# A change to a kernel

A Trainium2 kernel in Tile. Each change is traced through the code before it is run; then its result is given, and at the end why.

## The reference

~~~python
import numpy as np
import jax
import jax.numpy as jnp
def _softmax(x, axis=-1):
    return jax.nn.softmax(x, axis=axis)
def _gelu(x):
    return jax.nn.gelu(x, approximate=True)
def _silu(x):
    return jax.nn.silu(x)
def _sigmoid(x):
    return jax.nn.sigmoid(x)
def _layernorm(x, axis=-1, eps=1e-05):
    m = jnp.mean(x, axis=axis, keepdims=True)
    v = jnp.var(x, axis=axis, keepdims=True)
    return (x - m) / jnp.sqrt(v + eps)
def _scatter_add(tgt, idx, src, axis=0):
    return tgt.at[idx].add(src)
def _segment_sum(src, seg, n):
    return jax.ops.segment_sum(src, seg, n)
kernel_name = 'mk_sandwich_d1_jaxref_r4_343e3b'
def setup_inputs(seed: int=0):
    np.random.seed(seed)
    _w = jnp.asarray
    def _L0_attn_setup():
        import jax, jax.numpy as jnp
        import numpy as np
        H = 16
        G = 4
        THETA = 10000.0
        def _rope(x, cos, sin):
            x0 = x[..., ::2]
            x1 = x[..., 1::2]
            r0 = x0 * cos - x1 * sin
            r1 = x0 * sin + x1 * cos
            return jnp.stack([r0, r1], axis=-1).reshape(x.shape)
        key = jax.random.key(seed)
        ks = jax.random.split(key, 5)
        B, S, D = (2, 512, 256)
        return {'x': jax.random.normal(ks[0], (B, S, D), jnp.float32), 'Wq': jax.random.normal(ks[1], (D, D), jnp.float32) * 0.02, 'Wk': jax.random.normal(ks[2], (D, D // G), jnp.float32) * 0.02, 'Wv': jax.random.normal(ks[3], (D, D // G), jnp.float32) * 0.02, 'Wo': jax.random.normal(ks[4], (D, D), jnp.float32) * 0.02}
    _L0_attn_in = _L0_attn_setup()
    def _L0_ffn_setup():
        import jax, jax.numpy as jnp
        import numpy as np
        THRESH_FACTOR = 0.7
        def ternary_quantize(w):
            delta = THRESH_FACTOR * jnp.mean(jnp.abs(w))
            return jnp.where(w > delta, 1.0, jnp.where(w < -delta, -1.0, 0.0)).astype(w.dtype)
        key = jax.random.key(seed)
        k1, k2, k3 = jax.random.split(key, 3)
        B, S, D_IN, D_OUT = (8, 1024, 256, 256)
        inp = {'input': jax.random.normal(k1, (B, S, D_IN), dtype=jnp.float32), 'weight': jax.random.normal(k2, (D_OUT, D_IN), dtype=jnp.float32) * (1.0 / np.sqrt(D_IN)), 'alpha': jnp.ones((1,), dtype=jnp.float32), 'bias': jax.random.normal(k3, (D_OUT,), dtype=jnp.float32) * (1.0 / np.sqrt(D_IN))}
        return inp
    _L0_ffn_in = _L0_ffn_setup()
    _d = {'L0_attn_x': _L0_attn_in['x'], 'L0_attn_Wq': _L0_attn_in['Wq'], 'L0_attn_Wk': _L0_attn_in['Wk'], 'L0_attn_Wv': _L0_attn_in['Wv'], 'L0_attn_Wo': _L0_attn_in['Wo'], 'L0_ffn_weight': _L0_ffn_in['weight'], 'L0_ffn_alpha': _L0_ffn_in['alpha'], 'L0_ffn_bias': _L0_ffn_in['bias']}
    _x0 = _d['L0_attn_x']
    _d['L0_attn_x'] = jax.random.normal(jax.random.fold_in(jax.random.key(seed), 1), (8, 1024, 256), dtype=_x0.dtype)
    del _x0
    return _d
def reference(L0_attn_x, L0_attn_Wq, L0_attn_Wk, L0_attn_Wv, L0_attn_Wo, L0_ffn_weight, L0_ffn_alpha, L0_ffn_bias):
    def _L0_attn_ref(x, Wq, Wk, Wv, Wo):
        import jax, jax.numpy as jnp
        import numpy as np
        H = 16
        G = 4
        THETA = 10000.0
        def _rope(x, cos, sin):
            x0 = x[..., ::2]
            x1 = x[..., 1::2]
            r0 = x0 * cos - x1 * sin
            r1 = x0 * sin + x1 * cos
            return jnp.stack([r0, r1], axis=-1).reshape(x.shape)
        B, S, D = x.shape
        hd = D // H
        Hkv = H // G
        q = x @ Wq
        k = x @ Wk
        v = x @ Wv
        k = jnp.repeat(k.reshape(B, S, Hkv, hd), G, axis=2)
        v = jnp.repeat(v.reshape(B, S, Hkv, hd), G, axis=2)
        inv = 1.0 / THETA ** (jnp.arange(0, D, 2, dtype=jnp.float32) / D)
        ang = jnp.arange(S, dtype=jnp.float32)[:, None] * inv[None, :]
        q = _rope(q, jnp.cos(ang)[None], jnp.sin(ang)[None])
        angk = ang[:, :hd // 2]
        k = _rope(k, jnp.cos(angk)[None, :, None, :], jnp.sin(angk)[None, :, None, :])
        q = q.reshape(B, S, H, hd).transpose(0, 2, 1, 3)
        k = k.transpose(0, 2, 1, 3)
        v = v.transpose(0, 2, 1, 3)
        scores = jnp.einsum('bhqd,bhkd->bhqk', q, k) / jnp.sqrt(jnp.float32(D))
        p = jax.nn.softmax(scores, axis=-1)
        o = jnp.einsum('bhqk,bhkd->bhqd', p, v)
        o = o.transpose(0, 2, 1, 3).reshape(B, S, D)
        return o @ Wo
    def _L0_ffn_ref(input, weight, alpha, bias):
        import jax, jax.numpy as jnp
        import numpy as np
        THRESH_FACTOR = 0.7
        def ternary_quantize(w):
            delta = THRESH_FACTOR * jnp.mean(jnp.abs(w))
            return jnp.where(w > delta, 1.0, jnp.where(w < -delta, -1.0, 0.0)).astype(w.dtype)
        w_ternary = ternary_quantize(weight)
        w_eff = w_ternary * alpha
        out = jnp.einsum('bsd,od->bso', input, w_eff) + bias
        return out
    x = L0_attn_x
    x = x + _layernorm(_L0_attn_ref(_layernorm(x, axis=-1), L0_attn_Wq, L0_attn_Wk, L0_attn_Wv, L0_attn_Wo), axis=-1)
    x = x + _layernorm(_L0_ffn_ref(_layernorm(x, axis=-1), L0_ffn_weight, L0_ffn_alpha, L0_ffn_bias), axis=-1)
    return x
_drawn_inputs = setup_inputs
def setup_inputs(seed=0):
    import zlib
    import numpy as np
    out = dict(_drawn_inputs(seed))
    spreads = {}
    factors = {'L0_attn_Wq': 3.738, 'L0_attn_Wk': 3.697, 'L0_ffn_bias': 8.0}
    for name, (base, spread) in spreads.items():
        noise = np.random.default_rng([zlib.crc32(name.encode()), seed]).standard_normal(out[name].shape)
        drawn = base * np.exp(spread * noise) if base else spread * noise
        out[name] = jnp.asarray(drawn.astype(out[name].dtype))
    for name, factor in factors.items():
        out[name] = (out[name] * factor).astype(out[name].dtype)
    return out
~~~

## The kernel

This version passes the check below. Parts that the changes do not touch are left out, as marked.

~~~python
from contextlib import ExitStack
import concourse.bass as bass
import concourse.tile as tile
from concourse import mybir
from concourse.masks import make_identity
from concourse._compat import with_exitstack
F32 = mybir.dt.float32
F32R = mybir.dt.float32r
AF = mybir.ActivationFunctionType
ALU = mybir.AluOpType
AX = mybir.AxisListType
PSUM = bass.MemoryType.PSUM
DRAM = bass.MemoryType.DRAM
P = 128
H = 16
HKV = 4
G = H // HKV
HD = 16
UT = 4
UQ = UT * P
# ... lines 21 to 23 left out
def kernel_body(
    ctx: ExitStack,
# ... lines 26 to 40 left out
    out: bass.AP,
):
    nc = tc.nc
    B, S, D = x.shape
    DK = HKV * HD
    ROT = D + DK
    QKV = ROT + DK
    ND = D // P
    NK = S // P
    UPB = S // UQ
    NU = B * UPB
    NROW = 3 * HD
    SPU = G * NK
    NSTEP = NU * SPU
    LEAD, START = 13, 10
    const = ctx.enter_context(tc.tile_pool(name="const", bufs=1))
    xp = ctx.enter_context(tc.tile_pool(name="xp", bufs=2))
# ... lines 58 to 69 stand in the diff
        t = xp.tile([P, UT, D], F32, tag=tag, name=f"{tag}_{u}", bufs=bufs)
        src = x[b, half * UQ : (half + 1) * UQ, :].rearrange("(t p) d -> p t d", p=P)
        for ts in (slice(0, 2), slice(2, 4)) if u == 0 else (slice(0, 4),):
            nc.sync.dma_start(out=t[:, ts, :], in_=src[:, ts, :])
        return t
    x_sb = {0: load_x(0, "x", 2)}
    ident = const.tile([P, P], F32, name="ident")
    make_identity(nc, ident)
    mhalf = const.tile([P, 2], F32, name="mhalf")
    nc.gpsimd.memset(mhalf, -0.5)
    fill = const.tile([32, 2, P], F32, name="fill")
    for i, value in enumerate((0.0, -1.0)):
        nc.gpsimd.memset(fill[:, i, :], value)
    ident_r = const.tile([P, P], F32R, name="ident_r")
    nc.scalar.copy(ident_r, ident)
    wqkv = tailp.tile([P, ND, QKV], F32, tag="hl0", name="wqkv")
    for src, lo, n in ((w_q, 0, D), (w_k, D, DK), (w_v, ROT, DK)):
        nc.sync.dma_start(
            out=wqkv[:, :, lo : lo + n], in_=src.rearrange("(c p) n -> p c n", p=P)
        )
    cos_q_sb, sin_q_sb = (const.tile([P, S], F32, name=f"{n}_q_sb") for n in ("cos", "sin"))
    cos_k_sb = const.tile([P, NK, DK // 2], F32, name="cos_k_sb")
    sin_k_sb = const.tile([P, NK, DK], F32, name="sin_k_sb")
    nc.sync.dma_start(out=cos_k_sb, in_=cos_k)
    nc.sync.dma_start(out=sin_k_sb, in_=sin_k)
    fill_d = dram.tile([2, 32 * P], F32, tag="fill", name="fill_d", bufs=1)
    for half in range(UPB):
        tok = slice(half * UQ, (half + 1) * UQ)
        nc.sync.dma_start(out=cos_q_sb[:, tok], in_=cos_q[:, tok])
        nc.sync.dma_start(out=sin_q_sb[:, tok], in_=sin_q[:, tok])
        if half == 0:
# ... lines 101 to 105 left out
    bias_bc = const.tile([P, D], F32, name="bias_bc")
# ... lines 107 to 110 left out
    for i in range(2):
        q_st.append(const.tile([P, G, 2, UQ], F32R, name=f"q_st{i}"))
    for i in range(3):
        k_st.append(const.tile([P, 2, S], F32R, name=f"k_st{i}"))
        v_aug.append(const.tile([P, NK, HKV, 32], F32, name=f"v_aug{i}"))
    def fill_rows(st, value, lo, n):
        flat = "p c t -> p (c t)" if len(st.shape) == 3 else "p j c t -> p (j c t)"
        for a in range(2):
            dst = st[64 * a + lo : 64 * a + lo + n].bitcast(F32).rearrange(flat)
# ... lines 120 to 127 left out
    def split_hi(eng, hi, src):
        if eng is nc.gpsimd:
            eng.tensor_scalar(hi, src, 1.0, 0.0, ALU.mult, ALU.add)
        else:
            nc.scalar.copy(hi, src)
    def split_lo(eng, lo, src, hi):
        eng.tensor_tensor(lo, src, hi.bitcast(F32), ALU.subtract)
    def split(eng, hi, lo, src, hi_eng=None):
        split_hi(hi_eng or eng, hi, src)
        split_lo(eng, lo, src, hi)
    def parts_of(w, name):
        return [const.tile(list(w.shape), F32R, name=name + l) for l in "hl"]
    def by_pairs(w):
        return w[:, :, :D].rearrange("p c (m e) -> p c e m", e=2)
    def by_place(w):
        return w[:, :, :D].rearrange("p c (e m) -> p c e m", e=2)
    spare = [1]
# ... lines 145 to 151 stand in the diff
    ffn = {}
    def measure():
        ffn["ones"] = work.tile([P, P], F32, tag="qt", name="ones", bufs=1)
        nc.gpsimd.memset(ffn["ones"], 1.0)
        ffn["w"] = tailp.tile([P, ND, D], F32, tag="a0", name="fw")
        nc.sync.dma_start(out=ffn["w"], in_=ffn_w.rearrange("(c p) d -> p c d", p=P))
    def add_up():
        part = ffn["part"] = small.tile([P, 1], F32, tag="part", name="part")
        nc.vector.tensor_reduce(part, ffn["w"], AX.XY, ALU.add, apply_absolute_value=True)
    def threshold():
        tot = psum([P, 1], "tot")
        nc.tensor.matmul(tot, ffn["ones"], ffn["part"], start=True, stop=True)
        delta = ffn["delta"] = small.tile([P, 2], F32, tag="delta", name="delta")
        for i, sign in enumerate((1.0, -1.0)):
            nc.scalar.mul(delta[:, i : i + 1], tot, sign / (D * D))
    def ternarize():
        fw, delta = ffn["w"], ffn["delta"]
        nc.gpsimd.tensor_scalar(delta, delta, THRESH_FACTOR, 0.0, ALU.mult, ALU.add)
        up = ffn["up"] = tailp.tile([P, ND, D], F32, tag="a1", name="up")
        down = tailp.tile([P, ND, D], F32, tag="x10", name="down")
# ... lines 172 to 174 left out
    def transpose_ternary():
        pt = psum([P, ND, D], "pt_w")
# ... lines 177 to 182 left out
    def ln_stats(src):
        n = src.shape[1]
        mv = small.tile([P, 2, 2], F32, tag="mv", name="mv")[:, :n]
        st = small.tile([P, 2, 6], F32, tag="bnst", name="bnst")
# ... lines 187 to 190 left out
        sc = small.tile([P, 2, 2], F32, tag="lnsc", name="lnsc")[:, :, :n]
        nc.gpsimd.tensor_scalar(sc[:, 1, :], mv[:, :, 1], EPS, 1.0, ALU.add, ALU.mult)
        nc.gpsimd.tensor_tensor(sc[:, 1, :], sc[:, 1, :], mhalf[:, :n], ALU.pow)
        nc.gpsimd.tensor_scalar(sc[:, 0, :], mv[:, :, 0], -1.0, 0.0, ALU.mult, ALU.add)
        return mv, sc
    def ln_apply(eng, dst, src, stats):
        mv, sc = stats
        for t in range(src.shape[1]):
            if eng is nc.scalar:
                eng.activation(dst[:, t, :], src[:, t, :], AF.Identity, bias=sc[:, 0, t : t + 1])
                eng.mul(dst[:, t, :], dst[:, t, :], sc[:, 1, t : t + 1])
                continue
            eng.tensor_scalar(
                dst[:, t, :],
                src[:, t, :],
                sc[:, 0, t : t + 1] if eng is nc.gpsimd else mv[:, t, 0:1],
                sc[:, 1, t : t + 1],
                ALU.add if eng is nc.gpsimd else ALU.subtract,
                ALU.mult,
            )
    def transposed(src, tag, name, copy=nc.scalar.copy):
# ... lines 212 to 217 left out
        dst = work.tile([P, ND, 2 * P], F32R, tag=tag, name=name, bufs=2 if tag[0] == "x" else 1)
# ... lines 219 to 221 left out
    def chunk(part, c):
        return part[c] if isinstance(part, list) else part[:, c]
    def product(out, left, right, terms=TERMS):
        steps = [(i, j, c) for i, j in terms for c in range(ND)]
        for k, (i, j, c) in enumerate(steps):
            nc.tensor.matmul(
                out,
                chunk(left[i], c),
# ... lines 230 to 233 left out
    def columns(parts, lo, n=P):
        return [part[:, :, lo : lo + n] for part in parts]
# ... lines 236 to 241 left out
    class Project:
        def __init__(self, u, eng):
            self.u, self.eng = u, eng
            self.b, self.half = divmod(u, UPB)
            self.xt, self.sc, self.hl = {}, {}, {}
            self.q_rot = None
            if u not in (1, 2):
                xn = qkp.tile([P, UT, D], F32, tag="xn", name=f"xn_{u}", bufs=2)
                xs = qkp.tile([P, 2, UT, D], F32R, tag="hl", name=f"xs_{u}")
                self.xn = [xn[:, 2 * p : 2 * p + 2, :] for p in range(2)]
                self.xs = [[xs[:, l, 2 * p : 2 * p + 2, :] for l in range(2)] for p in range(2)]
            else:
                self.xn = [
                    tailp.tile([P, 2, D], F32, tag=f"xn{p}", name=f"xn_{u}_{p}") for p in range(2)
                ]
                self.xs = [
                    [ep.tile([P, 2, D], F32R, tag="e", name=f"xs_{u}_{p}_{l}") for l in range(2)]
                    for p in range(2)
                ]
        def stats(self, p):
            self.sc[p] = ln_stats(x_sb[self.u][:, 2 * p : 2 * p + 2, :])
        def norm(self, p, eng=None):
            src = x_sb[self.u][:, 2 * p : 2 * p + 2, :]
            ln_apply(eng or self.eng, self.xn[p], src, self.sc[p])
        def hi(self, p, eng=None):
            split_hi(eng or self.eng, self.xs[p][0], self.xn[p])
        def lo(self, p, eng=None):
            split_lo(eng or self.eng, self.xs[p][1], self.xn[p], self.xs[p][0])
        def begin(self, p):
# ... lines 271 to 273 left out
            self.lo(p)
        def x(self, p, l):
            self.xt[p, l] = transposed(self.xs[p][l], f"xt{l}", f"xt{l}_{self.u}_{p}")
        def kv(self, p):
            if p == 0:
                self.pkv = psum([P, UQ], f"pkv_{self.u}")
            xt = [self.xt[p, l] for l in range(2)]
            product(self.pkv[:, self.tokens(p)], columns(wqkv_s, D, 2 * DK), xt)
            if p == 1:
                self.kv_t = qkp.tile([P, UQ], F32, tag="kv_t", name=f"kv_t_{self.u}")
                nc.scalar.copy(self.kv_t, self.pkv)
        def v(self):
            lo = 0 if self.u < 2 else DK
            pt = psum([P, UT, P], f"ptv_{self.u}")
            for t in range(UT):
                src = self.kv_t[lo:, t * P : (t + 1) * P]
                nc.tensor.transpose(pt[:, t, lo:], src, ident[lo:, lo:])
            if lo == 0:
                self.k_rot = qkp.tile([P, UT, DK], F32, tag="k_rot", name=f"k_rot_{self.u}")
# ... lines 293 to 295 left out
            nc.scalar.copy(
                v_aug[self.b % 3][:, self.half * UT : (self.half + 1) * UT, :, 0:HD],
                pt[:, :, DK:].rearrange("p t (r d) -> p t r d", d=HD),
            )
        def rotate_k(self):
            eng, ts = self.eng, slice(self.half * UT, (self.half + 1) * UT)
            rot = self.k_rot
            t2 = work.tile([P, UT, DK], F32, tag="t2k", name=f"t2k_{self.u}", bufs=1)
# ... lines 304 to 308 left out
            cos = cos_k_sb[:, ts].unsqueeze(3).to_broadcast([P, UT, DK // 2, 2])
            eng.tensor_tensor(pairs, pairs, cos, ALU.mult)
            eng.tensor_tensor(rot, rot, t2, ALU.add)
        def split_k(self):
            self.k_parts = qkp.tile([P, UT, 2, DK], F32R, tag="k_parts", name=f"ks_{self.u}")
            hi, lo = (self.k_parts[:, :, l] for l in range(2))
            split(self.eng, hi, lo, self.k_rot, nc.scalar)
        def k(self):
            pt = psum([P, UQ], f"ptk_{self.u}", F32R)
            for t in range(UT):
# ... lines 319 to 323 left out
            self.hl["k"] = ep.tile([P, UQ], F32R, tag="e", name=f"hlk_{self.u}")
            nc.scalar.copy(self.hl["k"], pt.bitcast(F32))
        def kv_and_dram(self):
# ... lines 327 to 329 left out
            d_k = dram.tile([DK, UQ], F32, tag="d_k", name=f"d_k_{u}")
# ... lines 331 to 335 left out
        def kt(self):
            rotate(
                self.eng, self.k_rot, cos_kt_sb[:, self.half], sin_kt_sb[:, self.half],
                work.tile([P, 2, P], F32, tag="t2k", name=f"t2k_{self.u}", bufs=1),
# ... lines 340 to 342 left out
            dk = self.dk = dram.tile([2, DK, UQ], F32, tag="dk", name=f"dk_{self.u}")
# ... lines 344 to 348 left out
        def q_product(self, p):
            if self.q_rot is None:
                self.q_rot = qkp.tile([P, 2, UQ], F32, tag="xn", name=f"q_rot_{self.u}", bufs=2)
            pq = psum([P, 2, 2 * P], f"pq_{self.u}_{p}")
# ... lines 353 to 357 left out
        def rotate_q(self, p, eng=None):
            eng = eng or self.eng
            ts = slice(self.half * UQ + 2 * p * P, self.half * UQ + 2 * (p + 1) * P)
            rot = self.q_rot[:, :, self.tokens(p)]
            t2 = work.tile([P, 2, 2 * P], F32, tag="t2", name=f"t2_{self.u}_{p}", bufs=1)
            rotate(eng, rot, cos_q_sb[:, ts], sin_q_sb[:, ts], t2)
        def split_q(self, p, parts=(0, 1), eng=None, hi_eng=None):
            if "q" not in self.hl:
                self.hl["q"] = qkp.tile([P, 2, 2, UQ], F32R, tag="hl", name=f"hlq_{self.u}")
            eng, src = eng or self.eng, self.q_rot[:, :, self.tokens(p)]
            hi, lo = (self.hl["q"][:, l, :, self.tokens(p)] for l in range(2))
            if 0 in parts:
                split_hi(hi_eng or eng, hi, src)
            if 1 in parts:
                split_lo(eng, lo, src, hi)
# ... lines 373 to 376 left out
        def q_to_dram(self):
            dq[self.u] = dram.tile([2, D, UQ], F32, tag="dq", name=f"dq_{self.u}")
# ... lines 379 to 383 left out
        def stack_keys(self):
            keys = slice(self.half * UQ, (self.half + 1) * UQ)
# ... lines 386 to 392 left out
    def row_pickers():
        sel = q_st[1].rearrange("p j c t -> p (j c t)")[:, : 4 * G * P]
        nc.vector.memset(sel.bitcast(F32), 0.0)
        sel = sel.rearrange("p (l e j x) -> p l e j x", l=2, e=2, j=G)
        selk = tailp.tile([P, 2, P], F32R, tag="hl1", name="selk")
        nc.vector.memset(selk.bitcast(F32), 0.0)
        half = small.tile([P, P // 2], F32, tag="half", name="half", bufs=1)
        nc.vector.tensor_tensor(half, ident[:, : P // 2], ident[:, P // 2 :], ALU.add)
        eye = half.rearrange("p (a j d) -> p j a d", a=2, j=G)
# ... lines 402 to 411 left out
        nc.vector.tensor_reduce(shift, rows, AX.XY, ALU.add)
        nc.vector.tensor_scalar(shift, shift, -1.0, None, ALU.mult)
        low = const.tile([8 * UT, 1], F32, name="low")
        rows = ident[: 8 * UT, : 8 * UT].rearrange("p (a l x) -> p a l x", a=2, l=2)[:, :, 1]
        nc.vector.tensor_reduce(low, rows, AX.XY, ALU.add)
        nc.vector.tensor_scalar(low, low, -1.0, None, ALU.mult)
        return sel, selk, shift, low
    class PickRows:
        def __init__(self, sels):
            self.sel, self.selk, self.shift = sels[:3]
        def k(self, u, r):
            ps = psum([P, UQ], f"pk_{u}_{r}")
            nc.tensor.matmul(ps, self.selk[:, r], projects[u].hl["k"], start=True, stop=True)
            nc.scalar.activation(
                k_st[0][:, r, u * UQ : (u + 1) * UQ], ps, AF.Identity, bias=self.shift
            )
        def q(self, j, c, p=None):
            tok = slice(0, UQ) if p is None else slice(2 * p * P, 2 * (p + 1) * P)
            ps = psum([P, UQ], f"pqs_{j}_{c}")[:, tok]
# ... lines 431 to 439 left out
            copy = nc.vector.tensor_copy if j == p == 0 else nc.scalar.copy
            copy(q_st[0][:, j, c, tok], ps)
    def stack_queries(u):
        for a in range(2):
            for band, l in enumerate((0, 1, 0)):
                row = 64 * a + HD * band
                nc.sync.dma_start(
                    out=q_st[u % 2][row : row + HD].bitcast(F32),
                    in_=dq[u][l].rearrange("(a j c d) t -> a d j c t", c=ND, a=2, j=G)[a],
                )
        fill_rows(q_st[u % 2], 0, NROW, 64 - NROW if u == 1 else 2)
    mx = {}
    def block_queries(i, r2=slice(None)):
        u, j = divmod(i, G)
        if u < NU - 1:
            return q_st[u % 2][:, j, r2, :]
# ... lines 456 to 508 stand in the diff
        nc.vector.tensor_reduce(m, halves, AX.X, ALU.max)
    def shift_rows(i):
        m = mhl.pop(i)
        pm = psum([8 * UT, P], f"pm_{i}")
        nc.tensor.transpose(pm, m.rearrange("p a l x -> p (a l x)"), ident)
        mh = work.tile([8 * UT, P], F32R, tag="mh", name=f"mh_{i}")
        nc.scalar.copy(mh, pm)
        mhl[i] = pm, mh
    def shift_low(i):
        pm, mh = mhl.pop(i)
        ml = work.tile([8 * UT, P], F32R, tag="ml", name=f"ml_{i}")
        nc.vector.scalar_tensor_tensor(ml, mh.bitcast(F32), sels[3], pm, ALU.mult, ALU.add)
        n = 4 * UT
        for a in range(2):
            row = 64 * a + NROW
            dst = block_queries(i)[row : row + 2].bitcast(F32)
            if len(dst.shape) == 4:
                dst = dst.rearrange("l j c t -> l (j c) t")
            shifts[i] = nc.sync.dma_start(out=dst, in_=ml[n * a : n * a + n, :].bitcast(F32)).ins
    es, av_ps, av_sb, d_av = {}, {}, {}, {}
    def exp_scores(n, r2, a, sc):
        i, kt = divmod(n, NK)
        queries = block_queries(i, r2)
        rows = slice(64 * a, 64 * a + 64)
        nc.tensor.matmul(
            sc if len(queries.shape) == 2 else sc.rearrange("p (j t) -> p j t", j=G),
            k_st[(i // G // UPB) % 3][rows, r2, kt * P : (kt + 1) * P],
            queries[rows],
# ... lines 537 to 558 stand in the diff
            av_ps[0] = ps_av.tile([P, UQ], F32, tag="av", name=f"av_{i}")
        for kt in range(first // UQ, (end - 1) // UQ + 1):
            lo, hi = max(first - kt * UQ, 0), min(end - kt * UQ, UQ)
            for r in (1, 2, 3, 0):
                nc.tensor.matmul(
                    av_ps[0][32 * r : 32 * r + 32, lo:hi],
                    va[:, kt, r, :],
                    es[i * NK + kt, r // 2, r % 2][:, lo:hi],
                    start=(kt == 0 and lo == 0),
                    stop=(kt == NK - 1 and hi == UQ),
                )
    def av_out(i):
        u, j = divmod(i, G)
        a = av_sb[u, j] = avp.tile([P, UQ], F32, tag="avsb", name=f"avsb_{i}")
        if i < NU * G - 1:
            nc.scalar.copy(a, av_ps[0])
        else:
            half = UQ // 2
            nc.scalar.copy(a[:, :half], av_ps[0][:, :half])
            nc.vector.tensor_copy(a[:, half:], av_ps[0][:, half:])
        if u < NU - 1:
            if j == 0:
                d_av[u] = dram.tile([H, 32, UQ], F32, tag="d_av", name=f"d_av_{u}")
            nc.sync.dma_start(out=d_av[u][HKV * j : HKV * (j + 1)], in_=a)
    class Tail:
        width = 2
        def __init__(self, u):
            self.u = u
            self.xr = load_x(u, "xr", 1)
            self.a, self.on, self.hl, self.xt, self.x1, self.sc = {}, {}, {}, {}, {}, {}
        def new(self, what, p):
            shape, dtype = ([P, 2, 2, D], F32R) if what == "hl" else ([P, 2, D], F32)
            return tailp.tile(shape, dtype, tag=f"{what}{p}", name=f"{what}_{self.u}_{p}")
        def eng(self, p):
            return nc.gpsimd
        def copy(self, p):
            return nc.scalar.copy
        def tiles(self, p):
            return slice(self.width * p, self.width * (p + 1))
        def fetch(self):
            for c in range(2):
                self.on[c] = self.new("xn", c)
                nc.sync.dma_start(
                    out=self.on[c].rearrange("p t d -> p (t d)"),
                    in_=d_av[self.u][8 * c : 8 * c + 8, 0:HD, :],
                )
            self.den = small.tile([P, UQ // 8], F32, tag="den", name=f"den_{self.u}", bufs=1)
            nc.sync.dma_start(
                out=self.den, in_=d_av[self.u][:, HD, :].rearrange("i (g t) -> i g t", g=8)
            )
        def invert(self):
            nc.vector.reciprocal(self.den, self.den)
            d_rec = dram.tile([2, 2 * HKV, UQ], F32, tag="d_rec", name=f"d_rec_{self.u}")
            nc.sync.dma_start(
                out=d_rec.rearrange("c i (g t) -> (c i g) t", g=8), in_=self.den
            )
            for c in range(2):
                self.a[c] = self.new("a", c)
                nc.sync.dma_start(
                    out=self.a[c].rearrange("p t d -> p (t d)"),
                    in_=d_rec[c].unsqueeze(1).to_broadcast([2 * HKV, HD, UQ]),
                )
        def scale(self, c):
# ... lines 622 to 629 left out
        def split(self, p):
            hl = self.hl[p] = self.new("hl", p)
            if self.eng(p) is nc.gpsimd:
# ... lines 633 to 636 left out
        def x(self, p, l):
            self.xt[p, l] = transposed(self.hl[p][:, l], f"ot{l}", f"ot{l}_{self.u}_{p}")
        def attn(self, p):
            pa = psum([P, self.width, D], f"pa_{self.u}_{p}")
# ... lines 641 to 644 left out
        def add(self, p):
            x1 = self.x1[p] = self.new("x1", p)
            ln_apply(self.eng(p), x1, self.a[p], self.sc[p])
            self.eng(p).tensor_tensor(x1, x1, self.xr[:, self.tiles(p), :], ALU.add)
        def norm(self, p):
            self.on[p] = self.new("xn", p)
            ln_apply(self.eng(p), self.on[p], self.x1[p], self.sc[p])
        def stats_a(self, p):
            self.sc[p] = ln_stats(self.a[p])
            self.add(p)
        def stats_x(self, p):
            self.sc[p] = ln_stats(self.x1[p])
            self.norm(p)
            self.split(p)
        def stats_f(self, p):
            self.sc[p] = ln_stats(self.a[p])
            self.end(p)
        def ffn(self, p):
            eng = self.eng(p)
            pf = psum([P, self.width, D], f"pf_{self.u}_{p}")
# ... lines 665 to 668 left out
            bias = bias_bc.unsqueeze(1).to_broadcast([P, self.width, D])
            if eng is nc.gpsimd:
                nc.scalar.activation(f, pf, AF.Identity, scale=alpha_bc)
# ... lines 672 to 674 left out
        def end(self, p):
            u, f = self.u, self.a[p]
            ln_apply(self.eng(p), f, f, self.sc[p])
            self.eng(p).tensor_tensor(f, self.x1[p], f, ALU.add)
            b, half = divmod(u, UPB)
            tiles = out[b, half * UQ : (half + 1) * UQ, :].rearrange("(t p) d -> p t d", p=P)
            nc.sync.dma_start(out=tiles[:, self.tiles(p), :], in_=f)
    class LastTail(Tail):
        width = 1
        def __init__(self, u):
            super().__init__(u)
            self.xn = qkp.tile([P, UT, D], F32, tag="xn", name="xn_last", bufs=2)
        def new(self, what, p):
# ... lines 688 to 690 left out
            if what == "hl":
                tile = k_st[i][:, p // 2, (p % 2) * 2 * D : (p % 2 + 1) * 2 * D]
# ... lines 693 to 700 left out
        def n(self, t):
            pt = psum([P, G, HKV, 32], f"po_{self.u}_{t}")
            for j in range(G):
                nc.tensor.transpose(
                    pt[:, j].rearrange("p r d -> p (r d)"),
                    av_sb[self.u, t][:, j * P : (j + 1) * P],
                    ident,
                )
            if self.eng(t) is nc.gpsimd:
                po = work.tile([P, G, HKV, 32], F32, tag="qt", name=f"pos_{self.u}_{t}", bufs=1)
                nc.scalar.copy(po, pt)
                pt = po
            rec = small.tile([P, G, HKV], F32, tag="rec", name=f"rec_{self.u}_{t}")
            nc.vector.reciprocal(rec, pt[:, :, :, HD])
            self.on[t] = self.new("xn", t)
            nc.vector.tensor_tensor(
                self.on[t][:, 0, :].rearrange("p (j r d) -> p j r d", r=HKV, d=HD),
                pt[:, :, :, 0:HD],
                rec.unsqueeze(3).to_broadcast([P, G, HKV, HD]),
# ... lines 720 to 722 left out
        def o(self, p):
            xt = transposed(self.hl[p][:, :, 0, :], "ot0", f"ot_{self.u}_{p}", self.copy(p))
# ... lines 725 to 727 left out
        def sa(self, p):
            self.sc[p] = ln_stats(self.a[p])
        sf = sa
        def sx(self, p):
            self.sc[p] = ln_stats(self.x1[p])
        def warm(self, n):
            for _ in range(n):
                nc.tensor.matmul(self.junk, ident_r, k_st[1][:, 0, :UQ], start=True, stop=True)
    todo = {}
    def at(step, f, *args):
        assert step >= -START
        todo.setdefault(step, []).append((f, args))
# ... lines 740 to 742 left out
    def begin_tail(u):
        tails[u] = Tail(u) if u < NU - 1 else LastTail(u)
    def part(of, u, name, *args):
        getattr(of[u], name)(*args)
    wo_s = []
    def prepare_wo():
        wo = tailp.tile([P, ND, D], F32, tag="xn1", name="wo")
        rows = w_o.rearrange("(r c h d) n -> h r d c n", r=HKV, c=2, h=2)
        for i in range(2 * HKV):
            nc.sync.dma_start(out=wo[HD * i : HD * (i + 1)], in_=rows[i // HKV, i % HKV])
        wo_s.extend(parts_of(wo, "wo"))
        split(nc.gpsimd, *wo_s, wo)
    def load(u):
        x_sb[u] = load_x(u, "x", 2)
    P_PARTS = (
        (26, "begin", 0), (33, "x", 0, 0), (34, "x", 0, 1), (37, "begin", 1), (43, "x", 1, 0),
        (45, "x", 1, 1), (49, "kv_and_dram"), (51, "q", 0), (52, "kt"), (53, "v"), (55, "q", 1),
        (57, "q_to_dram"),
    )
    L_PARTS = (
        (10, "n", 0), (13, "o", 0), (15, "attn", 0), (16, "stats_a", 0), (19, "stats_x", 0),
        (21, "n", 1), (22, "x", 0), (23, "o", 1), (23, "ffn", 0), (24, "attn", 1),
        (25, "stats_a", 1), (25, "stats_f", 0), (26, "n", 2), (27, "stats_x", 1), (28, "o", 2),
        (29, "attn", 2), (29, "x", 1), (30, "stats_a", 2), (30, "ffn", 1), (31, "stats_f", 1),
    )
    T_PARTS = (
        (1, "fetch"), (7, "invert"), (8, "scale", 0), (9, "scale", 1), (12, "attn", 0),
        (15, "attn", 1), (15, "stats_a", 0), (17, "stats_a", 1), (19, "stats_x", 0),
        (23, "stats_x", 1), (24, "x", 0, 0), (25, "x", 0, 1), (26, "ffn", 0), (27, "x", 1, 0),
        (29, "x", 1, 1), (31, "ffn", 1), (31, "stats_f", 0), (33, "stats_f", 1),
    )
    P_FIRST = (47, 51, 52, 54, 57, 58, 59, 60, 62, 61, 63, 64)
    T_LAST = (1, 3, 4, 5, 9, 10, 11, 14, 17, 20, 21, 21, 22, 24, 25, 26, 23, 27)
    warm = []
    def keep_warm(n):
        for _ in range(n):
            nc.tensor.matmul(warm[0], ident_r, sels[0][:, 0, 0], start=True, stop=True)
    x_parts = [("x", p, l) for p in range(2) for l in range(2)]
    def pick(name, *args):
        getattr(picks[0], name)(*args)
    def second(name, *args):
        return lambda: getattr(projects[1], name)(*args)
    def third(name, *args):
        return lambda: getattr(projects[2], name)(*args)
    def behind_shift(i, f, *args):
        with tc.issue_after(shifts[i]):
            f(*args)
    for k, fs in enumerate((
        [second("x", 1, 0), second("x", 1, 1), second("kv", 0)],
        [second("kv", 1), (pick, "q", 0, 0, 1), (pick, "q", 0, 1, 1), second("v"),
         second("rotate_k"), second("split_k")],
        [(pick, "q", 1, 0), (keep_warm, 1)],
        [(keep_warm, 3), second("k"), (keep_warm, 4), (pick, "k", 1, 0), (pick, "k", 1, 1),
# ... lines 796 to 798 left out
        [second("q_product", 1), third("stats", 1), third("hi", 0, nc.scalar), third("lo", 0),
         (pick, "q", 2, 0)],
        [(pick, "q", 2, 1), third("norm", 1, nc.scalar), third("hi", 1, nc.scalar),
         third("lo", 1), (keep_warm, 3), (fill_constant_parts, 1)],
# ... lines 803 to 812 left out
        [(behind_shift, 1, third("kt"))],
# ... lines 814 to 818 left out
    for u in range(3, NU):
        start = SPU * (u - 4)
        steps = P_FIRST if u == 3 else [k for k, *_ in P_PARTS]
# ... lines 822 to 829 left out
        for k, (_, *p) in zip(steps, P_PARTS):
            at(start + k, part, projects, u, *p)
    for u in range(2, NU):
        at(SPU * (u - 1) + 1, stack_queries, u)
    for u in range(NU - 1):
        start = SPU * (u + 1)
        at(start + 1, begin_tail, u)
        steps = [k for k, *_ in T_PARTS] if u < NU - 2 else T_LAST
        for k, (_, *p) in zip(steps, T_PARTS):
            at(start + k, part, tails, u, *p)
    at(SPU * (NU - 1) + 8, begin_tail, NU - 1)
    for k, *p in L_PARTS:
        at(SPU * (NU - 1) + k, part, tails, NU - 1, *p)
    def maxima_by(s):
        return s + 4 * START + 2 * sum(s >= k for k in (28, 36, 52, 68, 84, 100))
    def banked(f, args):
        return f in (shift_rows, threshold, transpose_ternary) or (
# ... lines 847 to 871 stand in the diff
                if banks == 0:
                    break
                banks -= 1
            ready.pop(0)
            f(*args)
            if f is shift_rows:
                split_later.append(args[0])
    def take_low():
        while split_later:
# ... lines 881 to 925 stand in the diff
        sels = row_pickers()
        warm.append(ps_av.tile([P, UQ], F32, tag="av", name="warm"))
        keep_warm(11)
        p0 = projects[0] = Project(0, nc.vector)
        p1 = projects[1] = Project(1, nc.gpsimd)
        for p in range(2):
            p0.stats(p)
        wqkv_s = parts_of(wqkv, "wqkv")
        nc.scalar.copy(by_place(wqkv_s[0]), by_pairs(wqkv))
        nc.scalar.copy(wqkv_s[0][:, :, D:], wqkv[:, :, D:])
        for p in range(2):
            p0.norm(p)
            p0.hi(p)
        for p in range(2):
            p0.lo(p)
        split_lo(nc.gpsimd, wqkv_s[1][:, :, D:], wqkv[:, :, D:], wqkv_s[0][:, :, D:])
# ... lines 942 to 947 left out
        for p in x_parts:
            part(projects, 0, *p)
# ... lines 950 to 956 left out
        p1.lo(0)
# ... lines 958 to 963 left out
        p0.rotate_q(1, nc.gpsimd)
        p0.k()
        spare[0] = 0
        picks.append(PickRows(sels))
        picks[0].q(0, 0, 0)
        p1.lo(1, nc.vector)
        picks[0].k(0, 0)
        picks[0].q(0, 1, 0)
        picks[0].k(0, 1)
        p1.x(0, 0)
        p1.x(0, 1)
        p0.split_q(1, eng=nc.gpsimd, hi_eng=nc.scalar)
        for n in range(-START, 0):
            start_step(n)
        s = 0
        while s < 8:
            s = window(s)
# ... lines 981 to 989 stand in the diff
        last.junk = ps_av.tile([P, UQ], F32, tag="av", name="junk")
        for name, p in (
            ("stats_x", 2), ("n", 3), ("warm", 5), ("o", 3), ("warm", 4), ("attn", 3), ("x", 2),
            ("warm", 4), ("sa", 3), ("ffn", 2), ("warm", 8), ("add", 3), ("sx", 3), ("sf", 2),
            ("norm", 3), ("split", 3), ("warm", 8), ("x", 3), ("end", 2), ("warm", 4), ("ffn", 3),
            ("stats_f", 3),
        ):
            getattr(last, name)(p)
def _tables(S, D, DK):
    import numpy as np
    inv = np.float32(1.0) / np.float32(10000.0) ** (
        np.arange(0, D, 2, dtype=np.float32) / np.float32(D)
    )
    ang = np.arange(S, dtype=np.float32)[:, None] * inv[None, :]
    c, s = np.cos(ang), np.sin(ang)
    ck, sk = (np.concatenate([t[:, : HD // 2]] * (DK // HD), axis=1) for t in (c, s))
    of_kt = [
        t.reshape(-1, UT, P, DK // 2).transpose(1, 3, 0, 2).reshape(P, -1, P) for t in (ck, sk)
# ... lines 1008 to 1022 left out
def kernel(**inputs):
# ... lines 1024 to 1033 left out
    for name, a in given.items():
        arrays[f"in_{name}"] = a
        args.append(
            nc.dram_tensor(
# ... lines 1038 to 1040 left out
    args.append(nc.dram_tensor("out_x", shape, F32, kind="ExternalOutput").ap())
# ... lines 1042 to 1045 left out
~~~

## The check

Each version is built for the chip and then run in the instruction-level simulator with its race detector on. The run must end, and the outputs must be finite and agree with the reference within bounds. A version can fail by a data race, a semaphore race, a deadlock, NaN or inf, wrong values, a read of memory that it has not written, or a refusal by the build. The simulator fills memory that was never written with NaN and refuses most reads of bytes that still belong to an earlier tile. Tile gives a tile its slot at its first write; tiles of one tag take their slots in the order in which the code first writes them, while other ready work may be reordered; a deadlock over slots is found when the kernel is built.

## Change 1, to the kernel above

~~~diff
--- before.py
+++ after.py
@@ -58,12 +58,12 @@
     small = ctx.enter_context(tc.tile_pool(name="small", bufs=4))
     work = ctx.enter_context(tc.tile_pool(name="work", bufs=2))
     qkp = ctx.enter_context(tc.tile_pool(name="qkp", bufs=1))
-    ep = ctx.enter_context(tc.tile_pool(name="ep", bufs=12))
+    ep = ctx.enter_context(tc.tile_pool(name="ep", bufs=13))
     avp = ctx.enter_context(tc.tile_pool(name="avp", bufs=5))
     tailp = ctx.enter_context(tc.tile_pool(name="tailp", bufs=1))
     dram = ctx.enter_context(tc.tile_pool(name="dram", bufs=3, space=DRAM))
-    ps_mx = ctx.enter_context(tc.tile_pool(name="ps_mx", bufs=2, space=PSUM))
-    ps_e = ctx.enter_context(tc.tile_pool(name="ps_e", bufs=3, space=PSUM))
+    ps_mx = ctx.enter_context(tc.tile_pool(name="ps_mx", bufs=3, space=PSUM))
+    ps_e = ctx.enter_context(tc.tile_pool(name="ps_e", bufs=4, space=PSUM))
     ps_av = ctx.enter_context(tc.tile_pool(name="ps_av", bufs=1, space=PSUM))
     def load_x(u, tag, bufs):
         b, half = divmod(u, UPB)
@@ -145,7 +145,7 @@
     def psum(shape, name, dtype=F32):
         if spare[0]:
             spare[0] += 1
-            if spare[0] % 5 < 2:
+            if spare[0] % 7 < 3:
                 return ps_mx.tile(shape, dtype, tag="sm", name=name)
         return ps_e.tile(shape, dtype, tag="se", name=name)
     wt = const.tile([P, ND, D], F32R, name="wt")
@@ -456,53 +456,40 @@
         return q_st[u % 2][:, :, r2, j * P : (j + 1) * P]
     def head_and_tile(i, r2, t):
         return r2 * UT + t if i // G < NU - 1 else 2 * t + r2
-    def max_scores(v):
-        i, k = divmod(v // 2, 2 * NK)
-        u, part = i // G, v % 2
-        if i == 0:
-            a, ch, t, r2 = 1 - part, k // NK, k // 2 % UT, k % 2
-        else:
-            a, ch, t, r2 = 1 - k % 2, part, k // 4, k // 2 % 2
+    unmeasured, taken, mhl, shifts = [[], []], [0], {}, {}
+    def max_half(a):
+        if taken[0] % (4 * NK) == 0:
+            i = taken[0] // (4 * NK)
+            mx[i] = small.tile([P, 2, 2 * UT, 2], F32, tag="mx", name=f"mx_{i}")
+            late = range(2) if i == 0 else (None,)
+            order = [
+                (i, t, r2, ch if first is None else first)
+                for first in late for t in range(UT) for r2 in range(2)
+                for ch in (range(2) if first is None else (first,))
+            ]
+            for queue in unmeasured:
+                queue.extend(order)
+        return a if unmeasured[a] else 1 - a
+    def max_scores(a):
+        i, t, r2, ch = unmeasured[a].pop(0)
+        u = i // G
         queries = block_queries(i, r2)
         queries = queries[:, t * P : (t + 1) * P] if u < NU - 1 else queries[:, t]
-        if part == 0:
-            sm[0] = ps_mx.tile([P, 2, 512], F32, tag="sm", name=f"sm_{i}_{k}")
-            if k == 0:
-                mx[i] = small.tile([P, 2, 2 * UT, 2], F32, tag="mx", name=f"mx_{i}")
-            reduced.clear()
         rows = slice(64 * a, 64 * a + 64)
-        scores = nc.tensor.matmul(
-            sm[0][:, part, :],
+        sm = ps_mx.tile([P, 512], F32, tag="sm", name=f"sm_{i}_{a}_{t}_{r2}_{ch}")
+        nc.tensor.matmul(
+            sm,
             queries[rows],
             k_st[(u // UPB) % 3][rows, r2, ch * 512 : (ch + 1) * 512],
             start=True,
             stop=True,
         )
-        if part == 0:
-            return
-        if reduced:
-            tc.declare_no_dep(scores.ins, early[0], reason="another bank")
-        if i == 0:
-            nc.vector.tensor_reduce(
-                mx[i][:, ::-1, head_and_tile(i, r2, t), ch], sm[0], AX.X, ALU.max
-            )
-        else:
-            reduce_halves(i, k, 2)
-        if k == 2 * NK - 1:
+        x = head_and_tile(i, r2, t)
+        nc.vector.tensor_reduce(mx[i][:, a, x, ch : ch + 1], sm, AX.X, ALU.max)
+        taken[0] += 1
+        if taken[0] % (4 * NK) == 0:
             shift_join(i)
-            due.append((v // 4 + (1 if i < 3 else 2), i))
-    def reduce_halves(i, k, n):
-        lo = len(reduced)
-        a, t, r2 = 1 - k % 2, k // 4, k // 2 % 2
-        early[0] = nc.vector.tensor_reduce(
-            mx[i][:, a, head_and_tile(i, r2, t), lo:n], sm[0][:, lo:n, :], AX.X, ALU.max
-        ).ins
-        reduced.extend(range(lo, n))
-    def reduce_early(v):
-        i, k = divmod(v // 2, 2 * NK)
-        if i > 0 and v % 2:
-            reduce_halves(i, k, 1)
-    sm, mhl, shifts, reduced, early = {}, {}, {}, [], [None]
+            due.append((taken[0] + (4 if i < 3 else 6), i))
     def shift_join(i):
         m = mhl[i] = small.tile([P, 2, 2, 2 * UT], F32, tag="mc", name=f"mc_{i}")
         halves = mx.pop(i).unsqueeze(2).to_broadcast([P, 2, 2, 2 * UT, 2])
@@ -537,22 +524,17 @@
             start=True,
             stop=True,
         )
-    def exp_one(s):
-        n, (a, r2) = s // 4, divmod(s % 4, 2)
+    def exp_half(s):
+        return s % 2
+    def exp_one(s, late=False):
+        n, (r2, a) = s // 4, divmod(s % 4, 2)
         assert n // NK in shifts
         i, kt = divmod(n, NK)
         e = es[n, r2, a] = ep.tile([P, UQ], F32, tag="e", name=f"e_{i}_{kt}_{r2}_{a}")
-        sc = ps_e.tile([P, 512], F32, tag="se", name=f"se_{i}_{kt}_{r2}_{a}")
+        pool, tag = (ps_mx, "sm") if late and a else (ps_e, "se")
+        sc = pool.tile([P, 512], F32, tag=tag, name=f"se_{i}_{kt}_{r2}_{a}")
         exp_scores(n, r2, a, sc)
         nc.scalar.activation(e, sc, AF.Exp, scale=1.0 / D**0.5)
-    def exp_two(n, r2):
-        i, kt = divmod(n, NK)
-        sc = ps_mx.tile([P, 2, 512], F32, tag="sm", name=f"se_{i}_{kt}_{r2}")
-        for a in range(2):
-            exp_scores(n, r2, a, sc[:, a, :])
-        for a in range(2):
-            e = es[n, r2, a] = ep.tile([P, UQ], F32, tag="e", name=f"e_{i}_{kt}_{r2}_{a}")
-            nc.scalar.activation(e, sc[:, a, :], AF.Exp, scale=1.0 / D**0.5)
     def av_piece(i, first, end):
         va = v_aug[(i // G // UPB) % 3]
         if first == 0:
@@ -847,25 +829,31 @@
             f is part and args[2] in ("x", "q", "v", "kv_and_dram", "attn", "ffn", "n", "o")
         )
     REGULAR = 40
-    ends = 4 * (NSTEP - LEAD)
+    LESS, MORE = 2, 10
+    LAG = 6
     ready = []
+    def at_hand():
+        return bool(due) and (due[0][0] <= taken[0] or taken[0] == 4 * NSTEP)
+    def waits_for_bank():
+        return any(banked(*p) for p in ready) or at_hand()
     def window_size(s):
         left = 4 * NK - s % (4 * NK)
-        if s >= ends:
-            return 4
-        if s == 6:
-            return 2
-        size = min(2 if s >= REGULAR and any(banked(*p) for p in ready) else 3, left, ends - s)
-        if left - size == 1:
-            size += 1 if size == 2 else -1
-        return size
-    maxima = [0]
+        if taken[0] == 4 * NSTEP:
+            return 4 - s % 4
+        size = 3 if s >= REGULAR and waits_for_bank() else 4
+        return left if left < 4 else 3 if left in (5, 6) else size
+    def maxima_of(s, size):
+        time = maxima_by(s + size)
+        n = time - taken[0]
+        if s >= REGULAR:
+            less = LESS if s >= 4 * 4 * NK else 0
+            n = max(time - less, min(time + MORE, taken[0] + (4 if size < 4 else 3))) - taken[0]
+        return max(0, min(n, 4 * NSTEP - taken[0]))
     def collect(n):
-        if due and due[0][0] <= maxima_by(4 * n + 4) // 4 - 1:
-            i = due.pop(0)[1]
-            ready.insert(0, (shift_rows, (i,)))
         ready.extend(todo.pop(n, ()))
     def do_parts(banks):
+        if at_hand():
+            ready.insert(0, (shift_rows, (due.pop(0)[1],)))
         while ready:
             f, args = ready[0]
             if banked(f, args):
@@ -881,45 +869,43 @@
             shift_low(split_later.pop(0))
     def start_step(n):
         for q in range(4):
-            max_scores(maxima[0])
-            maxima[0] += 1
+            max_scores(max_half((q + 1) % 2))
             if q == 1:
                 take_low()
         collect(n)
         do_parts(99)
-    behind, done, split_later = [], [], []
-    def av_windows(lag):
-        while len(behind) > lag:
-            i, s, size = behind.pop(0)
-            first = s % (4 * NK)
-            av_piece(i, first * P, (first + size) * P)
-            if first + size == 4 * NK:
+    done, split_later, av_at = [], [], [0]
+    def av_until(end):
+        i, first = divmod(av_at[0], 4 * NK)
+        last = min(end - i * 4 * NK, 4 * NK)
+        if last > first:
+            av_piece(i, first * P, last * P)
+            av_at[0] += last - first
+            if last == 4 * NK:
                 done.append(i)
     def window(s):
-        late, size = s >= ends, window_size(s)
+        late, size = taken[0] == 4 * NSTEP, window_size(s)
         if done:
             av_out(done.pop())
-        if late:
-            for r2 in range(2):
-                exp_two(s // 4, r2)
-        else:
-            end = min(maxima_by(s + size), 4 * NSTEP)
-            for q in range(max(size, end - maxima[0])):
-                if q < size:
-                    exp_one(s + q)
-                if maxima[0] < end:
-                    max_scores(maxima[0])
-                    maxima[0] += 1
-                if q == 0:
-                    take_low()
-            reduce_early(maxima[0])
+        n, half, end = maxima_of(s, size), None, s + size
+        first = s
+        while s < end or n > 0:
+            for _ in range(min(2, end - s)):
+                exp_one(s, late)
+                half = exp_half(s)
+                s += 1
+            if s - first <= 2:
+                take_low()
+            for _ in range(n if s == end else min(2, n)):
+                half = max_half(1 - half)
+                max_scores(half)
+                n -= 1
         take_low()
-        behind.append((s // (4 * NK), s, size))
-        for n in range(s // 4, (s + size) // 4):
-            collect(n)
-        do_parts(3 - size if REGULAR <= s < ends else 99)
-        av_windows(1 if late else 2)
-        return s + size
+        for step in range(first // 4, s // 4):
+            collect(step)
+        do_parts(4 - size if REGULAR <= first and not late else 99)
+        av_until(s - (4 if late else LAG))
+        return s
     E = mybir.EngineType
     due, picks = [], []
     with tc.manual_schedule(engines={E.PE, E.DVE, E.Activation, E.Pool}):
@@ -981,9 +967,9 @@
     with tc.manual_schedule(engines={E.PE, E.DVE, E.Activation}):
         while s < 4 * NSTEP:
             s = window(s)
-        av_windows(0)
-        av_out(NU * G - 1)
-        assert not (todo or due or ready or split_later)
+        av_until(s)
+        av_out(done.pop())
+        assert av_at[0] == s and not (todo or due or ready or split_later or done)
     spare[0] = 1
     with tc.manual_schedule(engines={E.PE, E.DVE, E.Activation, E.Pool}):
         last = tails[NU - 1]
~~~

### Trace

1. Hunks in order.
- Pools: `ep` goes 12→13; `ps_mx` becomes 3 buffers and `ps_e` 4; `ps_av` stays at 1.
- `psum()` now rotates modulo 7.
- `max_scores` takes one `[P, 512]` tile per half, with queues `unmeasured` and a counter `taken`. `reduce_early` and the `declare_no_dep` go away.
- `exp_one` changes order to (r2, a); late exponentials may use tag "sm"; `exp_two` goes.
- `window_size`, `maxima_of`, `at_hand` and `do_parts` change. Windows may now be 4 wide.
- `av_windows` (lag of two windows) becomes `av_until(s - LAG)`, with LAG = 6, or 4 when late.
- The end of the main loop is adapted.

2. PSUM. `sm` was `[P, 2, 512]` F32, two banks times 2, plus 3 plus 1 = 8. Now it is 3·1 + 4 + 1 = 8. The other `psum()` shapes, such as `[P, ND, D]` and `[P, UQ]`, fill at most 512 fp32, one bank. It fits. In spare mode counts 2, 7, 8, 9 go to "sm" and 3 to 6 to "se", so neither tag is overrun.

3. Maxima coverage. For i = 0 each queue gets 2·4·2 = 16 entries; otherwise 4·2·2 = 16. Two queues give 32 = 4·NK, so both are empty when `taken % 32 == 0`. In the start steps `max_half((q + 1) % 2)` gives a = 1, 0, 1, 0. The first 16 maxima use ch 0 and the next 16 use ch 1, as before. The output `mx[i][:, a, x, ch : ch + 1]` is `[P, 1]` in SBUF, from a single PSUM input. Every entry is written before `shift_join`.

4. Row tiles. Matmuls on rows 0-63 and 64-127 now run next to each other. The Trainium skill's PSUM page warns about two row tiles writing one bank. Each has its own one-bank tile, which closes this.

5. Is each shift ready before `assert n // NK in shifts`? Block 0: taken = 36 after step -2, `shift_rows(0)` runs there, and `take_low` runs in step -1. Block 1: the window 24→28 brings taken to 28+40+2 = 70 ≥ 68; its low part is taken in window 28→32, before exp s = 32. Later blocks: due is 32(i+1)+6 and `maxima_by(s) - LESS` is s+50, so it is met by about s = 32i-12. One size-3 window for the bank and one for the low part fit before 32i. Closed.

6. `ep` slots. `av_piece` reads all four `es` of a kt for any column range, so a kt is freed only when its fourth quarter is done. After a window at s, the oldest live score is floor4(s-6), at most 9 tiles; a window of 4 makes 13. The cap at a block edge also leaves at most s = 32i+9, again 13. Are all four tiles written when read? With end = s-6, the last is at most s-7+3 < s; with lag 4, at most s-2. Closed. Project 2's `xs` tiles share the tag. Their release parts are partly left out; with size-4 windows from s = 0, twelve are live, which leaves one slot.

7. `ps_av`. `av_until` finishes at most one block per call, and the next window's `av_out(done.pop())` comes before the next call's allocation. The single slot is safe.

8. What reads the result of `av_out`? `Tail.fetch` reads `d_av[u][8 * c : 8 * c + 8, 0:HD, :]`. Rows 12 to 15 are written only by `av_out(4u+3)`. With B = 128(u+1), that block's exponentials end at B. `fetch` stands at step 32(u+1)+1, so it is collected by the window whose end reaches B+8. It runs in `do_parts`, which precedes `av_until` in that window. The write is emitted first only if the previous window ended at s' with s'-6 ≥ B, so s' ≥ B+6.
- Sizes 3,3,3: s' = B+6, in time.
- Sizes 3,4 or 4,3: s' = B+7, in time.
- Sizes 4,4: s' = B+4, and `av_until(B-2)` has not finished the block.

So two size-4 windows after B put the read ahead of the write, unless a banked part stands before `fetch`.

9. Does a banked part block it? Project p has `("x", 0, 0)` at 32(p-4)+33, the same step for p = u+4, registered earlier. With size 4, `do_parts(0)` breaks on it and `fetch` is delayed past the next `av_out`. That protects u ≤ 11. For u = 12, 13 and 14 there is no such project.

10. Take u = 13, B = 1792. At step 449 the printed parts are `stats_f` of tail 12, `stack_queries(15)`, `begin_tail(13)` and `fetch`. None is banked. The sizes before B, with only tail 12 active (banked parts at steps 440, 441, 442, 443, 445, 447) and `taken` near its floor: 1760→1764 (x collected, no bank), →1767, →1771, →1774, →1777, →1780. There taken is about 1833 ≥ 1830, so the shift takes the bank. Then →1783, →1787 (step 445 collected), left 5 gives 3 →1790, left 2 gives →1792 with two banks, so ffn 447 is done there.

11. At 1792 `ready` is empty and `at_hand()` is false, so the window is 4: →1796, `av_until(1790)`. Step 448 has no printed banked part, so the next is 4: →1800. `done` is empty at its start, so there is no `av_out`. `collect(449)` and `do_parts(0)` run `fetch` and the `den` load of `d_av[13]`. Only afterwards does `av_until(1794)` complete block 55, and the next window emits its `av_out`. Tile orders by the program, so the load does not wait for a later write; that write is made to follow it.

12. Is the size assumption fragile? A different lead of `taken` could move the shift by a window. The same pattern recurs at B = 1920 (u = 14, `T_LAST` also starts with 1), and B = 1664 is a further chance. The passing code had windows of at most 3 in this range and a lag of two windows, so `av_out` stood before the third window's parts. Lines 822 to 829 and 740 to 742 are left out and could add parts.

13. End of the loop: late windows align to 4, `av_until(2048)` completes block 63, and `av_out(done.pop())` matches. `n 0` at step 490 is emitted from s ≥ 1964, after block 60's `av_out`. Closed.

14. Weighing. The pools, shifts and slots hold. The fault that remains is the `fetch` of rows 12 to 15 of a DRAM tile before they are written in that tile's life; with `bufs=3` those bytes still belong to an earlier `d_av`. The forecast is a refused read of unwritten or stale bytes, with some doubt from the unseen lines.

Verdict before the run: it reads memory that it has not written, or goes out of bounds (chance of passing: 36 in 100).

### Result

The version produced NaN or inf.

~~~text
NonfiniteError: d_av_12_19823 has 2048 nan elements, 25%
~~~

## Trying a fix

Steps 8 and 9 found this: `d_av_12` is tail 12's tile, B = 1664. The `den` load takes 16·512 = 8192 values; 2048, 25%, are heads 12 to 15, which block 51 writes. `fetch` must wait one step, in both part lists.

~~~diff
--- before.py
+++ after.py
@@ -749,5 +749,5 @@
     )
     T_PARTS = (
-        (1, "fetch"), (7, "invert"), (8, "scale", 0), (9, "scale", 1), (12, "attn", 0),
+        (2, "fetch"), (7, "invert"), (8, "scale", 0), (9, "scale", 1), (12, "attn", 0),
         (15, "attn", 1), (15, "stats_a", 0), (17, "stats_a", 1), (19, "stats_x", 0),
         (23, "stats_x", 1), (24, "x", 0, 0), (25, "x", 0, 1), (26, "ffn", 0), (27, "x", 1, 0),
@@ -755,5 +755,5 @@
     )
     P_FIRST = (47, 51, 52, 54, 57, 58, 59, 60, 62, 61, 63, 64)
-    T_LAST = (1, 3, 4, 5, 9, 10, 11, 14, 17, 20, 21, 21, 22, 24, 25, 26, 23, 27)
+    T_LAST = (2, 3, 4, 5, 9, 10, 11, 14, 17, 20, 21, 21, 22, 24, 25, 26, 23, 27)
     warm = []
     def keep_warm(n):
~~~

`fetch` is now collected only by a window ending at B+12 or later, so starting at B+8 or later. The window before reached `av_until` with at least B+2, so the unit's last `av_out` is already emitted, whatever the sizes. `fetch` still precedes `invert` at 7 and 3, and no tile is added. Left-out parts at the moved step, and a later fault in tails 13 to 15 that this one hid, are the remaining risk. Chance of passing: 83 in 100.

The patched version passed the check.

The run confirms the moved `fetch`; it tests neither list alone, nor was it run on a chip. It is a cure: the tiles and windows stay, and `fetch` starts a step later in all fifteen tails. "heads 12 to 15" should be rows 12 to 15: by `prepare_wo` heads 3, 7, 11 and 15. "`fetch` must wait one step" is one way; running `av_until` and `av_out` before `do_parts` is another.

## Why change 1 failed

A load takes what writes stand before it in program order: Tile makes a later write wait for the read, never the reverse. The rule comes from the code, which issues `fetch` by step but `av_out` by window. Before the change, windows of at most 3 and a lag of two windows put `av_out` ahead of any window that could collect step +1. A chip would read unwritten or old HBM bytes, so it is harmed.

The trace in hindsight. The right cause was reached, but step 14 forecast a refused read, whereas the check reported NaN. Steps 8 and 9 decided it, and they hold.

Step 14 also expected that "those bytes still belong to an earlier `d_av`"; the message shows NaN in them instead. Step 12 ranked `B = 1664` as only "a further chance", yet it is the case reported, ahead of the u = 13 worked in step 10. Step 5 is wrong for the first of its "later blocks": with `4 if i < 3 else 6` block 2 is due at 100, not 102, and for `s` below 128 `LESS` is not subtracted and `maxima_by` has not yet reached s + 52 below 100. By the printed rules blocks 2, 3 and 4 still reach their due counts at about s = 54, 84 and 114, before 64, 96 and 128.

The slot claim for project 2 in step 6 and the freedom from other parts in steps 10 to 12 rested on left-out lines. The first run shows that such lines do not protect u = 12. The pass of the patched version bears out that pools, shifts and slots hold.

To carry over. When a change widens emission windows or alters the lag of a producer that is emitted by window, recompute for each fixed-step consumer the earliest window that can collect it, and compare that with the window that emits the producer's last write, above all in units where no other part delays the consumer.
